# A change to a kernel

A Trainium2 kernel in raw Bass. Each change is traced through the code before it is run; then its result is given, and at the end why.

## The inputs

From the reference program:

~~~python
kernel_name = 'mk_dlrm_tower_d1_rec_r8_2ba5e7'
~~~

The reference program's inputs, by name, type and shape:

~~~text
dense_ctx: float32 [512, 16]
ids: int32 [512, 39]
tbl_0: float32 [1000, 16]
tbl_1: float32 [125000, 16]
tbl_2: float32 [1000, 16]
tbl_3: float32 [125000, 16]
tbl_4: float32 [12500, 16]
tbl_5: float32 [1000, 16]
tbl_6: float32 [125000, 16]
tbl_7: float32 [12500, 16]
tbl_8: float32 [1250, 16]
tbl_9: float32 [12500, 16]
tbl_10: float32 [125000, 16]
tbl_11: float32 [125000, 16]
tbl_12: float32 [12500, 16]
tbl_13: float32 [125000, 16]
tbl_14: float32 [1000, 16]
tbl_15: float32 [12500, 16]
tbl_16: float32 [1250, 16]
tbl_17: float32 [12500, 16]
tbl_18: float32 [1250, 16]
tbl_19: float32 [125000, 16]
tbl_20: float32 [1250, 16]
tbl_21: float32 [125000, 16]
tbl_22: float32 [125000, 16]
tbl_23: float32 [12500, 16]
tbl_24: float32 [125000, 16]
tbl_25: float32 [1250, 16]
tbl_26: float32 [1000, 16]
tbl_27: float32 [12500, 16]
tbl_28: float32 [125000, 16]
tbl_29: float32 [1250, 16]
tbl_30: float32 [125000, 16]
tbl_31: float32 [12500, 16]
tbl_32: float32 [1250, 16]
tbl_33: float32 [1250, 16]
tbl_34: float32 [1250, 16]
tbl_35: float32 [1000, 16]
tbl_36: float32 [1000, 16]
tbl_37: float32 [1000, 16]
tbl_38: float32 [125000, 16]
W_top1: float32 [272, 512]
b_top1: float32 [512]
W_top2: float32 [512, 256]
b_top2: float32 [256]
W_top3: float32 [256, 1]
L0_rec_W0: float32 [1, 1521, 128]
L0_rec_W1: float32 [1, 4992, 128]
~~~

## The kernel

This version passes the check below.

~~~python
from contextlib import ExitStack
import numpy as np
import concourse.bass as bass
from concourse import mybir
ALU = mybir.AluOpType
ACT = mybir.ActivationFunctionType
F32 = mybir.dt.float32
F32R = mybir.dt.float32r
BF16 = mybir.dt.bfloat16
I32 = mybir.dt.int32
U32 = mybir.dt.uint32
P = 128
FIELDS = 39
DIM = 16
BATCH = 512
BLOCK = 32
QUARTER = 10
BLOCKS = BATCH // BLOCK
GROUP = 128
GROUPS = BATCH // GROUP
COLS = BLOCK * DIM
SUB = P // DIM
SUBS = BLOCK // SUB
WIDE = FIELDS + 1
AHEAD = 23
TILES = 6
LEFT = FIELDS * (FIELDS + 1) // 2 - TILES * P
QUAD = 32
H1, H2 = 512, 256
def first_of_pair():
    return [p % FIELDS for p in range(P)]
def pair_tiles():
    first = first_of_pair()
    room = {i: TILES * first.count(i) for i in range(FIELDS)}
    partners = {i: [i] if i >= LEFT else [] for i in range(FIELDS)}
    need = {i: room[i] - len(partners[i]) for i in range(FIELDS)}
    open_fields = list(range(FIELDS))
    while open_fields:
        open_fields.sort(key=lambda i: (need[i], i))
        v = open_fields.pop(0)
        wins = need[v]
        for n, w in enumerate(open_fields):
            if n < wins:
                partners[v].append(w)
            else:
                partners[w].append(v)
                need[w] -= 1
        assert 0 <= wins <= len(open_fields)
    assert all(len(partners[i]) == room[i] for i in range(FIELDS))
    tiles = []
    for _ in range(TILES):
        tiles.append([partners[i].pop() for i in first])
    return tiles
def part_row(field, part):
    return QUAD * (field // QUARTER) + part * QUARTER + field % QUARTER
def selections():
    sel = np.zeros((P, TILES + 1, P), np.float32)
    back = np.zeros((P, WIDE), np.float32)
    tiles = [first_of_pair(), *pair_tiles()]
    for n, fields in enumerate(tiles):
        for p, i in enumerate(fields):
            for part in range(3):
                sel[part_row(i, part), n, p] = 1
    for i in range(FIELDS):
        for part in range(3):
            back[part_row(i, part), i] = 1
    return sel, back
def pair_rows():
    first, none = first_of_pair(), FIELDS * FIELDS
    ij = np.full((TILES + 1, P), none)
    ji = np.full((TILES + 1, P), none)
    for t, second in enumerate(pair_tiles()):
        for p, (i, j) in enumerate(zip(first, second)):
            ij[t, p] = i * FIELDS + j
            if i != j:
                ji[t, p] = j * FIELDS + i
    for n in range(3):
        for i in range(LEFT):
            ij[TILES, FIELDS * n + i] = i * FIELDS + i
    return ij, ji
NMLP = 4
STEPS = TILES + 1
TENSOR = dict(first=-3.51, second=(-3.43, -3.32, -3.09, -2.19, -1.71, -0.56),
              tile=(-0.0, 1.0, 2.0, 3.0, 4.0, 6.0), sum_squares=5.68, columns=-0.86, x1=8.68,
              dot=(10.74, 10.9, 11.77, 12.05))
SCALAR = dict(first=-2.73, high=(-1.73, -1.71, -0.8, -0.66, 4.2, 4.84), squares=2.8, sums=6.9, columns=0.41,
              x1=10.57, dot=(12.12, 12.27, 13.05, 13.06))
VECTOR = dict(product=(-4.16, -4.1, -3.16, -1.71, -1.14, -0.22), low=(-2.36, -1.86, -1.18, -0.66, 2.03, 3.28),
              squares=2.5, split=(-6.51, -6.31, -5.53, -5.32, -5.15), columns=0.72, x1=8.88)
GROUP_TENSOR = (dict(layer2=6.22, rate=2.58, tower=(23.18, 26.7, 31.41)),
                dict(layer2=6.11, rate=2.84, tower=(24.45, 27.61, 30.02)),
                dict(layer2=6.49, rate=2.72, tower=(22.71, 30.79, 31.9)))
GROUP_SCALAR = ((23.33, 26.23, 29.15, 32.32), (22.1, 26.57, 28.3, 32.76), (21.63, 26.88, 32.35, 75.59))
GROUP_VECTOR = (23.59, 23.68, 25.09)
def orders(tensor=TENSOR, scalar=SCALAR, vector=VECTOR, group_tensor=GROUP_TENSOR, group_scalar=GROUP_SCALAR,
           group_vector=GROUP_VECTOR):
    pe, act, dve = [], [], []
    for k in range(BLOCKS):
        for items, table in ((pe, tensor), (act, scalar), (dve, vector)):
            for name, steps in table.items():
                if isinstance(steps, float):
                    items.append((STEPS * k + steps, (name, k)))
                else:
                    items.extend((STEPS * k + step, (name, k, n)) for n, step in enumerate(steps))
    for g in range(GROUPS - 1):
        end = STEPS * (GROUP // BLOCK) * (g + 1)
        when = group_tensor[g]
        pe.extend((end + when["layer2"] + i / when["rate"], ("layer2", g, i)) for i in range(FIELDS))
        pe.extend((end + step, ("tower", g, n + 1)) for n, step in enumerate(when["tower"]))
        act.extend((end + step, ("tower", g, n)) for n, step in enumerate(group_scalar[g]))
        dve.append((end + group_vector[g], ("h1", g)))
    return [[what for _, what in sorted(items, key=lambda x: x[0])] for items in (pe, act, dve)]
def build(nc, table, ids, w0_ij, w0_ji, w1, sel, back, ident, dense, wt1, bt1, wt2, bt2, wt3, out):
    ctx = ExitStack()
    with ctx:
        def sb(name, shape, dt=F32):
            return ctx.enter_context(nc.sbuf_tensor(name, shape, dt))
        def bank(name, shape=(P, COLS), dt=F32):
            return ctx.enter_context(nc.psum_tensor(name, list(shape), dt))
        def sem(name):
            return ctx.enter_context(nc.semaphore(name))
        NPROD, NPART, NGATHER, NTURN = 5, 7, 3, 3
        pe_order, act_order, dve_order = orders()
        ids_sb = sb("ids_sb", [P, BLOCKS + 1, QUARTER], I32)
        rows = sb("rows", [P, BLOCKS, QUARTER], I32)
        gathered = sb("gathered", [P, NGATHER, QUARTER, DIM])
        rest = sb("rest", [P, QUARTER, DIM])
        parts = sb("parts", [P, 2, DIM // 2, QUAD, 2], BF16)
        turned = sb("turned", [P, NTURN, COLS], BF16)
        sel_f = sb("sel_f", [P, TILES + 1, P])
        sel_sb = sb("sel_sb", [P, TILES + 1, P], BF16)
        back_f = sb("back_f", [P, WIDE])
        back_sb = sb("back_sb", [P, WIDE], BF16)
        ident_f = sb("ident_f", [P, P])
        w0a = sb("w0a", [P, TILES + 1, P])
        w0b = sb("w0b", [P, TILES + 1, P])
        w0_hi = sb("w0_hi", [P, TILES + 1, P], F32R)
        w0_lo = sb("w0_lo", [P, TILES, P], F32R)
        first = sb("first", [P, 2, COLS])
        prod = sb("prod", [P, NPROD, COLS])
        prod_hi = sb("prod_hi", [P, NPART, COLS], F32R)
        prod_lo = sb("prod_lo", [P, NPART, COLS], F32R)
        square = sb("square", [P, 2, COLS])
        square_parts = sb("square_parts", [P, 2, COLS], F32R)
        x1 = sb("x1", [P, COLS])
        turned_hi = sb("turned_hi", [P, 2, SUBS, P], F32R)
        turned_lo = sb("turned_lo", [P, 2, SUBS, P], F32R)
        columns = sb("columns", [P, 2, SUBS, 2, WIDE], F32R)
        diag = sb("diag", [P, 2, SUBS, 2, SUB * WIDE], F32R)
        dots = sb("dots", [P, 2, WIDE, GROUP])
        w1_sb = sb("w1_sb", [P, FIELDS, P])
        dense_sb = sb("dense_sb", [P, GROUPS, DIM])
        dense_t = sb("dense_t", [DIM, BATCH])
        wt1_sb = sb("wt1_sb", [P, 2, H1])
        wtd_sb = sb("wtd_sb", [DIM, H1])
        wt2_sb = sb("wt2_sb", [P, H1 // P, H2])
        wt3_sb = sb("wt3_sb", [P, H2 // P])
        bt1_sb = sb("bt1_sb", [P, H1 // P])
        bt2_sb = sb("bt2_sb", [P, H2 // P])
        z2 = sb("z2", [P, GROUP])
        h1_dense = sb("h1_dense", [P, H1 // P, GROUP * (GROUPS - 1)])
        h1 = sb("h1", [P, H1 // P, GROUP])
        h2 = sb("h2", [P, H2 // P, GROUP])
        y = sb("y", [1, BATCH])
        copies = [bank(f"copies{i}") for i in range(3)]
        sums = [bank(f"sums{i}") for i in range(2)]
        ring = [bank(f"ring{i}") for i in range(2)]
        tower = bank("tower")
        dense_banks = [*sums, tower, sums[0]]
        h1_banks = [*copies, sums[0]]
        h2_banks = [sums[1], ring[0]]
        y_bank = ring[1]
        ids_in = sem("ids_in")
        sel_in = sem("sel_in")
        w0_in = sem("w0_in")
        w1_in = sem("w1_in")
        dense_in = sem("dense_in")
        tower_in = sem("tower_in")
        block_in = [sem(f"block_in{i}") for i in range(NGATHER)]
        diag_in = [sem(f"diag_in{i}") for i in range(2)]
        stored = sem("stored")
        ready = sem("ready")
        missing = sem("missing")
        zeroed = sem("zeroed")
        rows_ready = sem("rows_ready")
        dense_full = sem("dense_full")
        dense_stored = sem("dense_stored")
        rest_step = sem("rest_step")
        parts_ready = sem("parts_ready")
        turned_ready = sem("turned_ready")
        copied = sem("copied")
        first_ready = sem("first_ready")
        prod_ready = sem("prod_ready")
        hi_ready = sem("hi_ready")
        lo_ready = sem("lo_ready")
        tile_used = sem("tile_used")
        squared = sem("squared")
        square_hi = sem("square_hi")
        square_ready = sem("square_ready")
        square_used = sem("square_used")
        sums_stored = sem("sums_stored")
        ring_full = sem("ring_full")
        ring_drained = sem("ring_drained")
        ring_low = sem("ring_low")
        tower_full = sem("tower_full")
        tower_drained = sem("tower_drained")
        h1_summed = sem("h1_summed")
        last_h1_full = sem("last_h1_full")
        last_h1 = sem("last_h1")
        last_h2_full = sem("last_h2_full")
        last_h2 = [sem(f"last_h2_{n}") for n in range(H2 // P)]
        last_y_full = sem("last_y_full")
        last_y = sem("last_y")
        copy_order = [x for x in pe_order if x[0] in ("first", "second")]
        copy_no = {what: n for n, what in enumerate(copy_order)}
        ring_order = [("dense", 0)] + [x for x in pe_order if x[0] in ("columns", "x1", "dot")]
        ring_no = {what: n for n, what in enumerate(ring_order)}
        low_no = {what: n for n, what in enumerate(x for x in ring_order if x[0] in ("columns", "x1"))}
        def by_sub(of):
            return of[:, 0:SUBS * WIDE].rearrange("p (s i) -> p s i", i=WIDE)
        block = ctx.enter_context(nc.Block())
        @block.sync
        def _(sp):
            sp.dma_start(ids_sb[:], ids).then_inc(ids_in, 16)
            sp.dma_start(sel_f[:], sel).then_inc(sel_in, 16)
            sp.dma_start(back_f[:], back).then_inc(sel_in, 16)
            sp.dma_start(ident_f[:], ident).then_inc(sel_in, 16)
            sp.dma_start(w0a[:], w0_ij).then_inc(w0_in, 16)
            sp.dma_start(w0b[:], w0_ji).then_inc(w0_in, 16)
            sp.dma_start(dense_sb[:], dense.rearrange("(g b) d -> b g d", b=GROUP)).then_inc(dense_in, 16)
            sp.dma_start(wtd_sb[:], wt1[2 * P:2 * P + DIM, :]).then_inc(dense_in, 16)
            sp.dma_start(bt1_sb[:], bt1).then_inc(dense_in, 16)
            def load_weights(k):
                if k == 0:
                    sp.dma_start(wt1_sb[:], wt1[0:2 * P, :].rearrange("(k p) n -> p k n", p=P)).then_inc(tower_in, 16)
                if k == 1:
                    half = FIELDS // 2
                    by_field = w1.rearrange("(i j) h -> j i h", i=FIELDS)
                    sp.dma_start(w1_sb[:, 0:half, :], by_field[:, 0:half, :]).then_inc(w1_in, 16)
                    sp.dma_start(w1_sb[:, half:FIELDS, :], by_field[:, half:FIELDS, :]).then_inc(w1_in, 16)
                if k == 2:
                    sp.dma_start(wt2_sb[:], wt2.rearrange("(k p) n -> p k n", p=P)).then_inc(tower_in, 16)
                    sp.dma_start(wt3_sb[:], wt3).then_inc(tower_in, 16)
                    sp.dma_start(bt2_sb[:], bt2).then_inc(tower_in, 16)
            sp.wait_ge(zeroed, 3)
            for k in range(BLOCKS):
                sp.wait_ge(ring_low, low_no["columns", k] + 1)
                if k >= 2:
                    sp.wait_ge(ring_full, ring_no["dot", k - 2, SUBS - 1] + 1)
                for b in range(SUB):
                    sp.dma_start(diag[DIM * b:DIM * b + DIM, k % 2, :, :, WIDE * b:WIDE * b + WIDE].bitcast(F32),
                                 columns[DIM * b:DIM * b + DIM, k % 2, :, :, :].bitcast(F32))\
                        .then_inc(diag_in[k % 2], 16)
                load_weights(k)
            sp.wait_ge(last_y, 1)
            sp.dma_start(out.rearrange("b o -> o b"), y[:]).then_inc(stored, 16)
            sp.wait_ge(stored, 16)
        @block.gpsimd
        def _(pool):
            pool.memset(gathered[3 * QUAD:P, :, QUARTER - 1, :], 0.0).then_inc(missing, 1)
            pool.wait_ge(rows_ready, 1)
            for k in range(BLOCKS):
                if k >= NGATHER:
                    pool.wait_ge(parts_ready, k - NGATHER + 1)
                for q in range(QUARTER):
                    m = QUARTER * k + q
                    if m >= AHEAD:
                        pool.wait_ge(tile_used, TILES * (m - AHEAD) // QUARTER + 1)
                    n = P if 3 * QUARTER + q < FIELDS else 3 * QUAD
                    pool.indirect_dma_start(
                        gathered[0:n, k % NGATHER, q, :], None, table,
                        bass.IndirectOffsetOnAxis(ap=rows[0:n, k, q:q + 1], axis=0)).then_inc(block_in[k % NGATHER], 16)
        @block.vector
        def _(dve):
            dve.wait_ge(ids_in, 16)
            nc.vector.tensor_tensor(rows[:], ids_sb[:, 0:BLOCKS, :],
                                    ids_sb[:, BLOCKS:BLOCKS + 1, :].broadcast_to([P, BLOCKS, QUARTER]),
                                    ALU.add).then_inc(rows_ready, 1)
            nc.vector.memset(parts[:, :, :, 3 * QUARTER:QUAD, :], 0.0).then_inc(ready, 1)
            dve.wait_ge(sel_in, 48)
            nc.vector.tensor_copy(sel_sb[:], sel_f[:]).then_inc(ready, 1)
            nc.vector.tensor_copy(back_sb[:], back_f[:]).then_inc(ready, 1)
            dve.wait_ge(w0_in, 32)
            nc.vector.tensor_tensor(w0a[:], w0a[:], w0b[:], ALU.add).then_inc(ready, 1)
            dve.wait_ge(ready, 4)
            nc.vector.tensor_copy(w0_hi[:], w0a[:]).then_inc(ready, 1)
            dve.wait_ge(ready, 5)
            nc.vector.tensor_tensor(w0_lo[:], w0a[:, 0:TILES, :], w0_hi[:, 0:TILES, :], ALU.subtract).then_inc(ready, 1)
            nc.vector.tensor_tensor(w0_hi[QUAD:2 * QUAD, TILES, :], w0a[QUAD:2 * QUAD, TILES, :],
                                    w0_hi[QUAD:2 * QUAD, TILES, :], ALU.subtract).then_inc(ready, 1)
            nc.vector.memset(diag[:].bitcast(F32), 0.0).then_inc(zeroed, 1)
            nc.vector.memset(columns[:, :, :, 0, FIELDS:WIDE].bitcast(F32), 1.0).then_inc(zeroed, 1)
            nc.vector.memset(columns[:, :, :, 1, FIELDS:WIDE].bitcast(F32), 0.0).then_inc(zeroed, 1)
            def split(k, step):
                g = gathered[:, k % NGATHER, :, :].rearrange("p q (e t) -> p e q t", t=2)
                r = rest[:].rearrange("p q (e t) -> p e q t", t=2)
                high, middle, low = (parts[:, k % 2, :, QUARTER * n:QUARTER * n + QUARTER, :] for n in range(3))
                if step == 0:
                    dve.wait_ge(block_in[k % NGATHER], 16 * QUARTER * (k // NGATHER + 1))
                    if k == 0:
                        dve.wait_ge(missing, 1)
                    if k >= 2:
                        dve.wait_ge(turned_ready, k - 1)
                    nc.vector.tensor_copy(high, g).then_inc(rest_step, 1)
                if step == 1:
                    dve.wait_ge(rest_step, 3 * k + 1)
                    nc.vector.tensor_tensor(r, g, high, ALU.subtract).then_inc(rest_step, 1)
                if step == 2:
                    dve.wait_ge(rest_step, 3 * k + 2)
                    nc.vector.tensor_copy(middle, r).then_inc(rest_step, 1)
                if step == 3:
                    dve.wait_ge(rest_step, 3 * k + 3)
                    nc.vector.tensor_tensor(low, r, middle, ALU.subtract).then_inc(parts_ready, 1)
                if step == 4:
                    dve.wait_ge(parts_ready, k + 1)
                    if k >= NTURN:
                        was = k - NTURN
                        dve.wait_ge(copied, copy_no["second", was, TILES - 1] + 1)
                        dve.wait_ge(ring_full, ring_no["columns", was] + 1)
                    nc.vector.transpose(turned[:, k % NTURN, :].bitcast(U32).rearrange("p (b e) -> p e b", b=BLOCK),
                                        parts[:, k % 2, :, :, :].rearrange("p e r t -> p e (r t)").bitcast(U32))\
                        .then_inc(turned_ready, 1)
            def product(k, t):
                m = TILES * k + t
                n = copy_no["second", k, t]
                dve.wait_ge(first_ready, k + 1)
                dve.wait_ge(copied, n + 1)
                if m >= NPROD:
                    dve.wait_ge(lo_ready, m - NPROD + 1)
                nc.vector.tensor_tensor(prod[:, m % NPROD, :], first[:, k % 2, :], copies[n % 3][:], ALU.mult)\
                    .then_inc(prod_ready, 1)
            def low(k, t):
                m = TILES * k + t
                dve.wait_ge(hi_ready, m + 1)
                if m >= NPART:
                    dve.wait_ge(tile_used, m - NPART + 1)
                nc.vector.tensor_tensor(prod_lo[:, m % NPART, :], prod[:, m % NPROD, :],
                                        prod_hi[:, m % NPART, :], ALU.subtract).then_inc(lo_ready, 1)
            def square_low(k):
                dve.wait_ge(square_hi, k + 1)
                half = square_parts[64:P, k % 2, :]
                nc.vector.tensor_tensor(half, square[64:P, k % 2, :], half, ALU.subtract).then_inc(square_ready, 1)
            def columns_low(k):
                n = ring_no["columns", k]
                dve.wait_ge(ring_drained, n + 1)
                if k >= 2:
                    dve.wait_ge(diag_in[k % 2], 16 * SUB * (k // 2))
                nc.vector.tensor_tensor(columns[:, k % 2, :, 1, 0:FIELDS], by_sub(ring[n % 2])[:, :, 0:FIELDS],
                                        columns[:, k % 2, :, 0, 0:FIELDS], ALU.subtract).then_inc(ring_low, 1)
            def h1_sum(g):
                dve.wait_ge(tower_full, NMLP * g + 2)
                if g == 0:
                    dve.wait_ge(dense_stored, H1 // P)
                nc.vector.tensor_tensor(h1[:], tower[:].rearrange("p (n b) -> p n b", b=GROUP),
                                        h1_dense[:, :, GROUP * g:GROUP * g + GROUP], ALU.add).then_inc(h1_summed, 1)
            def turned_low(k):
                n = ring_no["x1", k]
                dve.wait_ge(ring_drained, n + 1)
                if k >= 2:
                    dve.wait_ge(ring_full, ring_no["dot", k - 2, SUBS - 1] + 1)
                nc.vector.tensor_tensor(turned_lo[:, k % 2, :, :], ring[n % 2][:].rearrange("p (s h) -> p s h", h=P),
                                        turned_hi[:, k % 2, :, :], ALU.subtract).then_inc(ring_low, 1)
            for what in dve_order:
                {"split": split, "columns": columns_low, "product": product, "low": low,
                 "squares": square_low, "x1": turned_low, "h1": h1_sum}[what[0]](*what[1:])
            dve.wait_ge(tower_in, 16 * 4)
            dve.wait_ge(last_h2_full, 2)
            nc.vector.tensor_scalar(h2[:, 1, :], h2_banks[1][:, 0:GROUP], bt2_sb[:, 1:2], 0.0,
                                    ALU.add, ALU.max).then_inc(last_h2[1], 1)
        @block.scalar
        def _(act):
            def store_columns(k):
                n = ring_no["columns", k]
                act.wait_ge(ring_full, n + 1)
                if k >= 2:
                    act.wait_ge(diag_in[k % 2], 16 * SUB * (k // 2))
                nc.scalar.copy(columns[:, k % 2, :, 0, 0:FIELDS], by_sub(ring[n % 2])[:, :, 0:FIELDS])\
                    .then_inc(ring_drained, 1)
            def store_first(k):
                n = copy_no["first", k]
                act.wait_ge(copied, n + 1)
                if k >= 2:
                    act.wait_ge(prod_ready, TILES * (k - 1))
                    act.wait_ge(squared, k - 1)
                nc.scalar.copy(first[:, k % 2, :], copies[n % 3][:]).then_inc(first_ready, 1)
            def high(k, t):
                m = TILES * k + t
                act.wait_ge(prod_ready, m + 1)
                if m >= NPART:
                    act.wait_ge(tile_used, m - NPART + 1)
                    act.wait_ge(lo_ready, m - NPART + 1)
                nc.scalar.copy(prod_hi[:, m % NPART, :], prod[:, m % NPROD, :]).then_inc(hi_ready, 1)
            def square_both(k):
                act.wait_ge(first_ready, k + 1)
                if k >= 2:
                    act.wait_ge(square_ready, k - 1)
                    act.wait_ge(square_used, k - 1)
                nc.scalar.activation(square[:, k % 2, :], first[:, k % 2, :], ACT.Square).then_inc(squared, 1)
                act.wait_ge(squared, k + 1)
                nc.scalar.copy(square_parts[:, k % 2, :], square[:, k % 2, :]).then_inc(square_hi, 1)
            def store_x1(k):
                act.wait_ge(tile_used, TILES * (k + 1))
                if k:
                    act.wait_ge(ring_full, ring_no["x1", k - 1] + 1)
                nc.scalar.copy(x1[:], sums[k % 2][:]).then_inc(sums_stored, 1)
            def store_turned(k):
                n = ring_no["x1", k]
                act.wait_ge(ring_full, n + 1)
                if k >= 2:
                    act.wait_ge(ring_full, ring_no["dot", k - 2, SUBS - 1] + 1)
                nc.scalar.copy(turned_hi[:, k % 2, :, :], ring[n % 2][:].rearrange("p (s h) -> p s h", h=P))\
                    .then_inc(ring_drained, 1)
            def store_dots(k, s):
                n = ring_no["dot", k, s]
                g, at = divmod(k * BLOCK + s * SUB, GROUP)
                act.wait_ge(ring_full, n + 1)
                if g >= 2 and at == 0:
                    act.wait_ge(tower_full, NMLP * (g - 2) + 2)
                nc.scalar.copy(dots[:, g % 2, :, at:at + SUB].rearrange("p i b -> p b i"),
                               ring[n % 2][:, 0:SUB * WIDE].rearrange("p (b i) -> p b i", i=WIDE))\
                    .then_inc(ring_drained, 1)
            def tower_step(g, step):
                act.wait_ge(tower_full, NMLP * g + step + 1)
                if step == 0:
                    last = nc.scalar.copy(z2[:], tower[:, 0:GROUP])
                if step == 1:
                    act.wait_ge(h1_summed, g + 1)
                    last = nc.scalar.activation(h1[:], h1[:], ACT.Relu)
                if step == 2:
                    for n in range(H2 // P):
                        last = nc.scalar.activation(h2[:, n, :], tower[:, GROUP * n:GROUP * n + GROUP], ACT.Relu,
                                                    bias=bt2_sb[:, n:n + 1])
                if step == 3:
                    last = nc.scalar.copy(y[:, GROUP * g:GROUP * g + GROUP], tower[0:1, 0:GROUP])
                last.then_inc(tower_drained, 1)
            def store_dense():
                act.wait_ge(ring_full, 1)
                nc.scalar.copy(dense_t[:], ring[0][0:DIM, :]).then_inc(ring_drained, 1)
                for n in range(H1 // P):
                    act.wait_ge(dense_full, n + 1)
                    nc.scalar.activation(h1_dense[:, n, :], dense_banks[n][:, 0:GROUP * (GROUPS - 1)], ACT.Identity,
                                         bias=bt1_sb[:, n:n + 1]).then_inc(dense_stored, 1)
            store_dense()
            for what in act_order:
                {"columns": store_columns, "first": store_first,
                 "high": high, "squares": square_both, "sums": store_x1, "x1": store_turned,
                 "dot": store_dots, "tower": tower_step}[what[0]](*what[1:])
            tower_step(GROUPS - 1, 0)
            for n in range(H1 // P):
                act.wait_ge(last_h1_full, n + 1)
                nc.scalar.activation(h1[:, n, :], h1_banks[n][:, 0:GROUP], ACT.Relu,
                                     bias=bt1_sb[:, n:n + 1]).then_inc(last_h1, 1)
            act.wait_ge(last_h2_full, 1)
            nc.scalar.activation(h2[:, 0, :], h2_banks[0][:, 0:GROUP], ACT.Relu, bias=bt2_sb[:, 0:1]).then_inc(last_h2[0], 1)
            act.wait_ge(last_y_full, 1)
            nc.scalar.copy(y[:, GROUP * (GROUPS - 1):], y_bank[0:1, 0:GROUP]).then_inc(last_y, 1)
        @block.tensor
        def _(pe):
            def free_ring(n):
                if n >= 2:
                    was = ring_order[n - 2]
                    if was in low_no:
                        pe.wait_ge(ring_low, low_no[was] + 1)
                    else:
                        pe.wait_ge(ring_drained, n - 1)
            def turn_dense():
                pe.wait_ge(dense_in, 16 * 3)
                pe.wait_ge(sel_in, 48)
                for g in range(GROUPS):
                    mm = pe.transpose(ring[0][0:DIM, GROUP * g:GROUP * g + GROUP], dense_sb[:, g, :], ident_f[:])
                mm.then_inc(ring_full, 1)
                pe.wait_ge(ring_drained, 1)
                for n in range(H1 // P):
                    if n == len(dense_banks) - 1:
                        pe.wait_ge(dense_stored, 1)
                    pe.matmul(dense_banks[n][:, 0:GROUP * (GROUPS - 1)], wtd_sb[:, P * n:P * n + P],
                              dense_t[:, 0:GROUP * (GROUPS - 1)], start=True, stop=True).then_inc(dense_full, 1)
            def fields_by_column(k):
                pe.wait_ge(turned_ready, k + 1)
                n = ring_no["columns", k]
                free_ring(n)
                for s in range(SUBS):
                    mm = pe.matmul(ring[n % 2][:, WIDE * s:WIDE * s + WIDE], turned[:, k % NTURN, P * s:P * s + P], back_sb[:],
                                   start=True, stop=True)
                mm.then_inc(ring_full, 1)
            def copy_rows(what):
                n = copy_no[what]
                kind, k = what[0:2]
                e = 0 if kind == "first" else 1 + what[-1]
                if kind == "first":
                    pe.wait_ge(turned_ready, k + 1)
                if n >= 3:
                    was = copy_order[n - 3]
                    if was[0] == "first":
                        pe.wait_ge(first_ready, was[1] + 1)
                    else:
                        pe.wait_ge(prod_ready, TILES * was[1] + was[2] + 1)
                pe.matmul(copies[n % 3][:], sel_sb[:, e, :], turned[:, k % NTURN, :],
                          start=True, stop=True).then_inc(copied, 1)
            def add_tile(k, t):
                m = TILES * k + t
                if t == 0:
                    pe.wait_ge(ready, 7)
                    if k == 0:
                        pe.wait_ge(dense_stored, H1 // P)
                if t == 0 and k >= 2:
                    pe.wait_ge(sums_stored, k - 1)
                pe.wait_ge(lo_ready, m + 1)
                hi, lo = prod_hi[:, m % NPART, :], prod_lo[:, m % NPART, :]
                to = sums[k % 2][:]
                pe.matmul(to, w0_hi[:, t, :], hi, start=(t == 0), stop=False)
                pe.matmul(to, w0_hi[:, t, :], lo, start=False, stop=False)
                pe.matmul(to, w0_lo[:, t, :], hi, start=False, stop=(t == TILES - 1)).then_inc(tile_used, 1)
            def add_squares(k):
                pe.wait_ge(square_ready, k + 1)
                pe.matmul(sums[k % 2][:], w0_hi[:, TILES, :], square_parts[:, k % 2, :], start=False, stop=False)\
                    .then_inc(square_used, 1)
            def turn_x1(k):
                pe.wait_ge(sums_stored, k + 1)
                n = ring_no["x1", k]
                free_ring(n)
                for s in range(SUBS):
                    mm = pe.transpose(ring[n % 2][:, P * s:P * s + P], x1[:, P * s:P * s + P], ident_f[:])
                mm.then_inc(ring_full, 1)
            def dot(k, s):
                n = ring_no["dot", k, s]
                pe.wait_ge(ring_low, low_no["x1", k] + 1)
                pe.wait_ge(diag_in[k % 2], 16 * SUB * (k // 2 + 1))
                free_ring(n)
                to = ring[n % 2][:, 0:SUB * WIDE]
                hi, lo = turned_hi[:, k % 2, s, :], turned_lo[:, k % 2, s, :]
                pe.matmul(to, hi, diag[:, k % 2, s, 0, :], start=True, stop=False)
                pe.matmul(to, hi, diag[:, k % 2, s, 1, :], start=False, stop=False)
                pe.matmul(to, lo, diag[:, k % 2, s, 0, :], start=False, stop=True).then_inc(ring_full, 1)
            def second_layer(g, i):
                if i == 0:
                    pe.wait_ge(w1_in, 32)
                    if g:
                        pe.wait_ge(tower_drained, NMLP * g)
                    pe.wait_ge(ring_drained, ring_no["dot", 4 * g + 3, SUBS - 1] + 1)
                mm = pe.matmul(tower[:, 0:GROUP], w1_sb[:, i, :], dots[:, g % 2, i, :],
                               start=(i == 0), stop=(i == FIELDS - 1))
                if i == FIELDS - 1:
                    mm.then_inc(tower_full, 1)
            def tower_step(g, step):
                pe.wait_ge(tower_drained, NMLP * g + step)
                if step == 1:
                    if g == 0:
                        pe.wait_ge(tower_in, 16 * 4)
                    for n in range(H1 // P):
                        to, cols = tower[:, GROUP * n:GROUP * n + GROUP], slice(P * n, P * n + P)
                        pe.matmul(to, wt1_sb[:, 0, cols], dots[:, g % 2, FIELDS, :], start=True, stop=False)
                        mm = pe.matmul(to, wt1_sb[:, 1, cols], z2[:], start=False, stop=True)
                if step == 2:
                    for n in range(H2 // P):
                        for j in range(H1 // P):
                            mm = pe.matmul(tower[:, GROUP * n:GROUP * n + GROUP], wt2_sb[:, j, P * n:P * n + P],
                                           h1[:, j, :], start=(j == 0), stop=(j == H1 // P - 1))
                if step == 3:
                    for j in range(H2 // P):
                        mm = pe.matmul(tower[0:1, 0:GROUP], wt3_sb[:, j:j + 1], h2[:, j, :],
                                       start=(j == 0), stop=(j == H2 // P - 1))
                mm.then_inc(tower_full, 1)
            def last_first_layer(n):
                to, cols = h1_banks[n][:, 0:GROUP], slice(P * n, P * n + P)
                pe.matmul(to, wt1_sb[:, 0, cols], dots[:, (GROUPS - 1) % 2, FIELDS, :], start=True, stop=False)
                pe.matmul(to, wtd_sb[:, cols], dense_t[:, GROUP * (GROUPS - 1):], start=False, stop=False)
            turn_dense()
            for what in pe_order:
                if what[0] in ("first", "second"):
                    copy_rows(what)
                else:
                    {"columns": fields_by_column,
                     "tile": add_tile, "sum_squares": add_squares, "x1": turn_x1, "dot": dot,
                     "layer2": second_layer, "tower": tower_step}[what[0]](*what[1:])
            pe.wait_ge(prod_ready, TILES * BLOCKS)
            pe.wait_ge(first_ready, BLOCKS)
            pe.wait_ge(sums_stored, BLOCKS)
            pe.wait_ge(ring_drained, ring_no["dot", BLOCKS - 1, SUBS - 1] + 1)
            last_first_layer(0)
            last_first_layer(1)
            for i in range(FIELDS):
                second_layer(GROUPS - 1, i)
            last_first_layer(2)
            last_first_layer(3)
            pe.wait_ge(tower_drained, NMLP * (GROUPS - 1) + 1)
            for n in range(H1 // P):
                pe.matmul(h1_banks[n][:, 0:GROUP], wt1_sb[:, 1, P * n:P * n + P], z2[:],
                          start=False, stop=True).then_inc(last_h1_full, 1)
            for j in range(H1 // P - 1):
                pe.wait_ge(last_h1, j + 1)
                for n in range(H2 // P):
                    pe.matmul(h2_banks[n][:, 0:GROUP], wt2_sb[:, j, P * n:P * n + P], h1[:, j, :],
                              start=(j == 0), stop=False)
            pe.wait_ge(last_h1, H1 // P)
            for n in range(H2 // P):
                pe.matmul(h2_banks[n][:, 0:GROUP], wt2_sb[:, H1 // P - 1, P * n:P * n + P],
                          h1[:, H1 // P - 1, :], start=False, stop=True).then_inc(last_h2_full, 1)
            for j in range(H2 // P):
                pe.wait_ge(last_h2[j], 1)
                mm = pe.matmul(y_bank[0:1, 0:GROUP], wt3_sb[:, j:j + 1], h2[:, j, :],
                               start=(j == 0), stop=(j == H2 // P - 1))
            mm.then_inc(last_y_full, 1)
def kernel(dense_ctx, ids, W_top1, b_top1, W_top2, b_top2, W_top3, L0_rec_W0, L0_rec_W1, **tables):
    import concourse.bacc as bacc
    from concourse.bass_utils import run_bass_kernel_spmd
    tabs = [np.asarray(tables[f"tbl_{i}"]) for i in range(FIELDS)]
    starts = np.cumsum([0] + [t.shape[0] for t in tabs])[:FIELDS]
    indices = np.zeros((4, BLOCK, BLOCKS + 1, QUARTER), np.int32)
    for f in range(4):
        n = min(QUARTER, FIELDS - QUARTER * f)
        of = np.asarray(ids)[:, QUARTER * f:QUARTER * f + n]
        indices[f, :, :BLOCKS, :n] = of.reshape(BLOCKS, BLOCK, n).transpose(1, 0, 2)
        indices[f, :, BLOCKS, :n] = starts[QUARTER * f:QUARTER * f + n]
    sel, back = selections()
    ij, ji = pair_rows()
    w0 = np.concatenate([np.asarray(L0_rec_W0)[0], np.zeros((1, P), np.float32)])
    arrays = {
        "table": np.concatenate(tabs),
        "ids": indices.reshape(P, BLOCKS + 1, QUARTER),
        "w0_ij": np.ascontiguousarray(w0[ij.T]),
        "w0_ji": np.ascontiguousarray(w0[ji.T]),
        "w1": np.asarray(L0_rec_W1)[0],
        "sel": sel,
        "back": back,
        "ident": np.eye(P, dtype=np.float32),
        "dense": np.asarray(dense_ctx),
        "wt1": np.asarray(W_top1),
        "bt1": np.ascontiguousarray(np.asarray(b_top1).reshape(-1, P).T),
        "wt2": np.asarray(W_top2),
        "bt2": np.ascontiguousarray(np.asarray(b_top2).reshape(-1, P).T),
        "wt3": np.ascontiguousarray(np.asarray(W_top3).reshape(-1, P).T),
    }
    nc = bacc.Bacc("TRN2", target_bir_lowering=False, num_devices=1)
    args = {n: nc.dram_tensor(n, a.shape, mybir.dt.from_np(a.dtype), kind="ExternalInput").ap() for n, a in arrays.items()}
    out = nc.dram_tensor("out", (BATCH, 1), F32, kind="ExternalOutput").ap()
    build(nc, **args, out=out)
    return run_bass_kernel_spmd(nc, [arrays], core_ids=[0]).results[0]["out"]
~~~

## The check

Each version is built for the chip and then run in the instruction-level simulator with its race detector on. The run must end, and the outputs must be finite and agree with the reference within bounds. A version can fail by a data race, a semaphore race, a deadlock, NaN or inf, wrong values, a read of memory that it has not written, or a refusal by the build. The simulator fills memory that was never written with NaN and refuses most reads of bytes that still belong to an earlier tile.

## Change 1, to the kernel above

~~~diff
--- before.py
+++ after.py
@@ -125,6 +125,7 @@
         rows = sb("rows", [P, BLOCKS, QUARTER], I32)
         gathered = sb("gathered", [P, NGATHER, QUARTER, DIM])
         rest = sb("rest", [P, QUARTER, DIM])
+        pause = sb("pause", [P, BLOCKS * QUARTER, 4])
         parts = sb("parts", [P, 2, DIM // 2, QUAD, 2], BF16)
         turned = sb("turned", [P, NTURN, COLS], BF16)
         sel_f = sb("sel_f", [P, TILES + 1, P])
@@ -270,6 +271,7 @@
                     pool.indirect_dma_start(
                         gathered[0:n, k % NGATHER, q, :], None, table,
                         bass.IndirectOffsetOnAxis(ap=rows[0:n, k, q:q + 1], axis=0)).then_inc(block_in[k % NGATHER], 16)
+                    pool.memset(pause[:, m, :], 0.0)
         @block.vector
         def _(dve):
             dve.wait_ge(ids_in, 16)
~~~

### Trace

1. The diff, hunk by hunk.
- Hunk 1 adds the SBUF tensor `pause`, shape [128, 160, 4], fp32, allocated between `rest` and `parts`. No PSUM bank or semaphore is touched.
- Hunk 2 adds `pool.memset(pause[:, m, :], 0.0)` on GpSimd after each `indirect_dma_start`, inside the `q` loop. It has no increment and no wait.

2. Does `pause` fit in SBUF? It takes 160 × 4 × 4 = 2560 bytes per partition. Existing tensors, in bytes per partition:
- ids_sb 680, rows 640, gathered 1920, rest 640, parts 2048, turned 3072: 9000.
- sel_f 3584, sel_sb 1792, back_f 160, back_sb 80, ident_f 512: 6128.
- w0a 3584, w0b 3584, w0_hi 3584, w0_lo 3072: 13824.
- first 4096, prod 10240, prod_hi 14336, prod_lo 14336, square 4096, square_parts 4096, x1 2048: 53248.
- turned_hi 4096, turned_lo 4096, columns 2×4×2×40×4 = 2560, diag 2×4×2×320×4 = 20480: 31232.
- dots 2×40×128×4 = 40960, w1_sb 39×512 = 19968: 60928.
- dense_sb 256, dense_t 2048, wt1_sb 4096, wtd_sb 2048, wt2_sb 4096, wt3_sb 8, bt1_sb 16, bt2_sb 8, z2 512, h1_dense 6144, h1 2048, h2 1024, y 2048: 24352.

The sum is 198712, or 201272 with `pause`. The Trainium skill, "SBUF — State Buffer", gives about 208 KiB usable on trn2 after the descriptor scratch, which is 212992 bytes. About 11.4 KiB stays free, room enough for alignment padding over some forty tensors.

3. Does moving later tensors break alignment? Every tensor after `rest` shifts by 2560 bytes, a multiple of 512, so bf16, fp32 and the `bitcast(U32)` views of `parts` and `turned` keep their alignment. All accesses go by name and index, none by raw address.

4. Is the index in range and unique? `m = QUARTER * k + q` is set at the top of the `q` body, before the memset.
- k=0, q=0: m=0, bytes 0 to 15.
- k=0, q=1: m=1, bytes 16 to 31.
- k=7, q=5: m=75, bytes 1200 to 1215.
- k=15, q=9: m=159, bytes 2544 to 2559, the last row of `BLOCKS * QUARTER` = 160.

Each memset writes its own 16 bytes on all 128 partitions. No two memsets overlap, so there is no write-after-write pair on GpSimd needing a semaphore.

5. Does anyone read `pause`, or write it from elsewhere? The name occurs only in the allocation and the memset. No unwritten bytes are read and no other engine or DMA meets these writes.

6. Is the operand legal? It is an fp32 SBUF slice of shape [128, 4] starting at partition 0, with unit step. The Trainium skill, "GPSIMD Engine Reference", lists `memset` among the engine's operations and bars only PSUM, which `pause` is not in.

7. Neighbours on the same engine. The instruction before each memset is the gather, which reads `rows[0:n, k, q:q + 1]` and writes `gathered[0:n, k % NGATHER, q, :]`; both are disjoint from `pause`. The instruction after is the next gather, preceded by `pool.wait_ge(parts_ready, k - NGATHER + 1)` when k ≥ 3 and q=0, or `pool.wait_ge(tile_used, ...)` when m ≥ 23. For m=23 that value is 6×0//10+1 = 1; for m=159 it is 6×136//10+1 = 82. These waits still stand after the memset of trip m−1 and before the gather of trip m, so they guard the same gathers as before. The `.then_inc(block_in[k % NGATHER], 16)` is chained on the DMA expression itself and stays there.

8. Do semaphore counts or deadlock freedom change? The memset adds no increment and no wait of its own. `block_in` still reaches 160 per block, as `16 * QUARTER * (k // NGATHER + 1)` expects: 160 at k=0, 960 at k=15. The memsets only delay the gathers. VectorE reads `gathered` only after that full count, and slot reuse is held by `parts_ready`, so a later gather alters no ordering.

9. The tail. The memset at m=159 is the last GpSimd instruction and nothing waits on it. It depends on no semaphore beyond those its gather already passed, so it completes. The output path runs through `last_y` and `stored`, and neither involves `pause`. Whether the builder objects to a tensor that is written and never read, the Trainium skill does not say, and the builder's lines are left out.

10. Weighing. Space fits with over 11 KiB to spare, values are untouched, and the waits keep their positions and counts. The riskiest new access is the run of unsynchronised memsets into one tensor; `m = QUARTER * k + q` closes it by giving each a separate 16-byte row. The forecast is a pass.

Verdict before the run: it passes the check (chance of passing: 92 in 100).

### Result

The version failed with a data race.

~~~text
RaceCondition: Serialization hazard (Pool instruction with Q7 core 0 writing SBUF partitions 96-111 then Pool instruction with Q7 core 6 writing SBUF partitions 96-111): the earlier instruction is Pool instruction #5 and engine Pool is only synchronized with Pool instructions through #4 when the current instruction issues; two Q7 cores both reading, or both writing, the same 16 SBUF partitions at the same time can corrupt data and hang the Pool engine (seen on trn2 hardware). Make the Pool engine wait for the earlier instruction's completion before it issues the current one.
Earlier instruction:
I-231 :  PL Memset out=[dt.float32@gathered_set+46224:[[480, 32], [160, 3], [1, 16]]] mode=Const constant=0  update:S[missing]++1
Current instruction:
I-236 :  PL Memset out=[dt.float32@pause_set:[[640, 128], [1, 4]]] mode=Const constant=0 
~~~

## Trying a fix

The message names two GpSimd memsets with no completed wait between them. The earlier, instruction #5 (I-231), clears `gathered[3 * QUAD:P, :, QUARTER - 1, :]`; its operand starts at partition 96, so Q7 core 0 writes 96-111. The current one, I-236, is the added `pool.memset(pause[:, m, :], 0.0)` at m=0; it starts at partition 0, so core 6 covers 96-111. `rows_ready` comes from VectorE and says nothing about #5. Disjoint bytes do not help, since the hazard goes by core and partitions. The later `pause` memsets all start at partition 0 and map alike. One repair is to make GpSimd wait for #5 to complete. #5 already increments `missing`, so one wait on it before the loop covers all 160 memsets.

~~~diff
--- before.py
+++ after.py
@@ -260,4 +260,5 @@
         def _(pool):
             pool.memset(gathered[3 * QUAD:P, :, QUARTER - 1, :], 0.0).then_inc(missing, 1)
+            pool.wait_ge(missing, 1)
             pool.wait_ge(rows_ready, 1)
             for k in range(BLOCKS):
~~~

After `pool.wait_ge(missing, 1)` the memset from partition 96 has completed before any `pause` memset issues, and those share one core mapping among themselves. `missing` is raised once, by an instruction ahead of the wait, and VectorE's own wait for 1 still holds, so neither a deadlock nor a semaphore race is added. The remaining risk is a hidden complaint about the interleaved gathers and memsets, or about a tensor never read; neither looks probable. Chance of passing: 94 in 100.

The patched version passed the check.

The run confirms that a Pool wait on `missing` ahead of the loop clears the reported hazard, and that no second fault lay behind it; the patched version was not run on a chip. It cures the fault by real ordering and keeps all of the change. It gives up at most an overlap of the early memset with the first gather, which already waits for `rows_ready`. A wait just before the `pause` memset at m=0 would not give up even that.

## Why change 1 failed

The rule comes from the message: two Q7 cores may not both read, or both write, the same 16 partitions at the same time, whichever bytes they touch. The cores are counted from the start partition of each instruction's operand, and Pool program order does not keep them apart.

Before the change only gathers followed the early memset on Pool, never a second memset. The message reports possible corruption and a hang, seen on trn2 hardware.

The trace in hindsight. Step 4 went wrong: "No two memsets overlap, so there is no write-after-write pair on GpSimd needing a semaphore." It compared only the new memsets with each other, and assumed that disjoint bytes are the whole test on this engine.

Step 7 took the neighbours to be gathers alone ("The instruction before each memset is the gather") and never went back to the existing memset at the head of the Pool block. The printed code shows its range `3 * QUAD:P` against the full range of `pause[:, m, :]`, and shows that the only wait on `missing` was `dve.wait_ge(missing, 1)`.

Step 6 cited the GPSIMD page for legality and passed over its warning that Pool program order does not order the cores. Step 10 therefore named the wrong riskiest access.

The counts recount correctly: 198712 and 201272 bytes, waits of 1 and 82, `block_in` at 160 and 960.

To carry over. When a change adds a Pool compute instruction, compare its operands with those of the other Pool compute instructions. Where two operands that are both read, or both written, start at different partitions and so give the same 16 partitions to different Q7 cores, check that Pool has waited for the earlier instruction's completion, directly or through another engine's semaphore, before it issues the later one. Disjoint tensors do not close that pair, nor does a wait that only another engine makes and does not pass on to Pool.
